# A change to a kernel

A Trainium2 kernel in raw Bass. Each change is traced through the code before it is run; then its result is given, and at the end why.

## The inputs

From the reference program:

~~~python
kernel_name = 'mk_adj_preln_d2_adj_r2_aa3cb6'
~~~

The reference program's inputs, by name, type and shape:

~~~text
x: float32 [128, 128, 128]
adj: float32 [128, 128]
L0_gnn_W1: float32 [128, 128]
L0_gnn_b1: float32 [128]
L0_gnn_W2: float32 [128, 128]
L0_gnn_b2: float32 [128]
L1_gnn_Wg0: float32 [128, 128]
L1_gnn_bg0: float32 [128]
L1_gnn_Wg1: float32 [128, 128]
L1_gnn_bg1: float32 [128]
L1_gnn_Wih: float32 [4, 512, 128]
L1_gnn_Whh: float32 [4, 512, 128]
L1_gnn_bih: float32 [4, 512]
L1_gnn_bhh: float32 [4, 512]
~~~

## The kernel

This version passes the check below. Parts that the changes do not touch are left out, as marked.

~~~python
from contextlib import ExitStack
import concourse.bass as bass
from concourse import mybir
F32 = mybir.dt.float32
ALU = mybir.AluOpType
ACT = mybir.ActivationFunctionType
AX_X = mybir.AxisListType.X
N = 128
F = 16
LEAF = 16
LEVELS = 4
SPLITS = [[64], [32, 96], [16, 48, 80, 112]]
LANES = 2 * LEVELS
QR_SWEEPS = 16
DEFLATE = 8.0 * 2.0 ** -24
QR_EPS2 = (2.0 ** -24) ** 2
TINY = 1e-30
REGULAR = 1e-12
REFINES = 3
BATCH, D = 128, 128
GB = 4
STREAMS = 4
ROUNDS = BATCH // (GB * STREAMS)
GW = GB * D
SKIPS = 4
LN_EPS = 1e-5
GATE_I, GATE_F, GATE_G, GATE_O = range(4)
TWIST = N // 2
HALF = GW // 2
GROUPS = BATCH // GB
RING = 8
FIRST = ROUNDS // 2 * STREAMS * GB
CELLS = [(1, 0, 0, N // 2), (1, 0, N // 2, N // 2)] + [(p, j, 0, N // p) for p in range(2, SKIPS + 1) for j in range(p)]
class Tally:
    def __init__(self, sem, base=0):
        self.sem, self.base, self.n = sem, base, 0
    def did(self, ins):
        ins.then_inc(self.sem, 1)
        self.n += 1
        return self.n
    def last(self, eng):
        eng.wait_ge(self.sem, self.base + self.n)
def build(nc, t_in, out):
    with ExitStack() as ctx:
        def sb(name, shape, dt=F32):
            return ctx.enter_context(nc.sbuf_tensor(name, shape, dt))
        def sem(name):
            return ctx.enter_context(nc.semaphore(name))
        banks = [ctx.enter_context(nc.psum_tensor(f"bank{i}", [128, 512], F32)) for i in range(8)]
# ... lines 50 to 57 left out
        A = sb("A", [N, N])
        uB = sb("uB", [N, 2, N])
        UC = sb("UC", [N, N, 3])
        Um = UC[:, :, 2]
        wB = sb("wB", [N, N])
        sc = sb("sc", [N, 64])
        h_neg = sb("h_neg", [N, 1])
        hB = sb("hB", [N, N])
        eB = sb("eB", [N, N])
        dB = sb("dB", [N, N])
        m = [sb(f"m{i}", [N, N]) for i in range(10)]
        PV = sb("PV", [N, 8 * GW])
        RC = sb("RC", [N, N * LANES])
        BIG = sb("BIG", [N, 8 * GW])
        leaf = sb("leaf", [N, 8 * LEAF + 64])
        half = sb("half", [N, 1])
        leaf3 = sb("leaf3", [N, 17 * LEAF])
        leaf2 = sb("leaf2", [N, 7 * LEAF])
        U = sb("U", [N, N])
        UT = sb("UT", [N, N])
        QT = sb("QT", [N, N])
        cnt = sb("cnt", [N, F])
        XG = sb("XG", [N, F])
        r32 = sb("r32", [N, F])
        r32b = sb("r32b", [N, F])
        D4 = sb("D4", [N, LEVELS, N])
        EV = sb("EV", [N, LEVELS, N])
        wrow = sb("wrow", [N, 6, N])
        V4 = sb("V4", [N, LEVELS, N])
        lam4 = sb("lam4", [N, LEVELS])
        X = sb("X", [N, BATCH, D])
        stats = sb("stats", [N, BATCH, 6])
        ln = sb("ln", [N, 4, BATCH])
        wT = sb("wT", [N, 2, SKIPS, 4 * D])
        adjT = sb("adjT", [N, N])
        bias_nat = sb("bias_nat", [4 * SKIPS, 2, D])
        ahead = sb("ahead", [N, STREAMS * GW])
        act_scratch = sb("act_scratch", [N, 1])
        bias = sb("bias", [N, 4 * SKIPS])
        W1, W2, Wg0, Wg1 = sb("W1", [N, D]), sb("W2", [N, D]), sb("Wg0", [N, D]), sb("Wg1", [N, D])
        b1 = sb("b1", [N, 1])
        b2B, bg0B, bg1B = sb("b2B", [N, D]), sb("bg0B", [N, D]), sb("bg1B", [N, D])
        G0 = sb("G0", [N, N])
        spare = sb("spare", [N, 16 * GW])
        w_nat = spare[:, 0:2 * SKIPS * 4 * D].rearrange("n (c p g h) -> n c p g h", c=2, p=SKIPS, g=4)
        X_CHUNKS = 4
# ... lines 104 to 116 left out
        def per_stream(name):
            return [sem(f"{name}{i}") for i in range(STREAMS)]
# ... lines 119 to 125 left out
        PARTS = sum(2 for _, j, _, _ in CELLS if j)
        MIX, LIN, ZED, CONV, CELL = range(5)
        TURN = CELL + len(CELLS)
        ORDER = [(LIN, i) for i in range(STREAMS)]             + [(n, i) for slot in range(ZED, TURN + 1) for pair, n in (((0, 1), slot), ((2, 3), slot - 1))
               for i in pair if n > LIN] + [(TURN + 1, i) for i in range(STREAMS)] + [(TURN, i) for i in (2, 3)]
        NORM_AT = [c for c, (p, j, _, _) in enumerate(CELLS) if p > 2 and j][:GB]
        adj_in = sem("adj_in")
        consts = sem("consts")
        v_ = sem("v_")
# ... lines 135 to 162 left out
        STEPS = N - 1
        ST, DEN, SGE1, SGE, K3, NHP, PT, R, ACOL = range(10, 19)
        MU = 8
        HUM, HU, HV, HG = range(20, 24)
        def two_sigma(k):
            return sc[:, 24 + k % 2:25 + k % 2]
        def sign(k):
            return sc[:, 26 + k % 2:27 + k % 2]
        def half_x(k):
            return sc[:, 28 + k % 2:29 + k % 2]
        def live(k):
            return slice(k + 1, N)
        def S_(i):
            return sc[:, i:i + 1]
        LP = slice(0, 1)
# ... lines 178 to 186 left out
        det, fresh, length, shrink, lift = (leaf3[LP, 11 * LEAF + c * (LEAF + 1):11 * LEAF + (c + 1) * (LEAF + 1)]
                                            for c in range(5))
# ... lines 189 to 199 left out
        QP = [ahead[:, (6 + c) * N:(7 + c) * N] for c in range(2)]
        QL = [ahead[:, (8 + c) * N:(9 + c) * N] for c in range(2)]
        DOUBLINGS = 6
        diag3 = BIG[:, 5 * GW:5 * GW + 3 * N]
        def squares_done(e):
            return 5 if e == 1 else 2 * e + 2
        def sum_done(e):
            return 2 * e + 5 if e < DOUBLINGS else 2 * DOUBLINGS + 4
        def powers_kept(e):
            return 6 if e == 1 else 3 * e + (2 if e < DOUBLINGS else 1)
        def sum_kept(e):
            return 2 if e == 0 else 3 * e + (6 if e < DOUBLINGS - 1 else 5 if e < DOUBLINGS else 3)
        def batches(v):
            return v.rearrange("p (b t) -> p b t", b=GB)
        def nodes(v):
            return v.rearrange("p (n b) -> p n b", b=GB)
        def window(v, p, j, w0, nw):
            first = w0 * p + j
            return nodes(v)[:, first:first + (nw - 1) * p + 1:p, :]
        bank = [[banks[2 * i + c % 2][:] for c in range(4)] for i in range(STREAMS)]
        def gate(i, q, T):
            return banks[2 * i + (q in (GATE_F, GATE_O))][:, HALF * (q in (GATE_G, GATE_O)):][:, 0:T]
        x_dram = t_in["x"].rearrange("b n d -> n b d")
        out_dram = out.rearrange("b n d -> n b d")
        STAT_LAG = 2
        def stat_at(k):
            return max(0, k - STAT_LAG) + sum(k > 10 * (e + 1) for e in range(BATCH - STEPS + STAT_LAG))
        @block.sync
        def _(sp):
# ... lines 229 to 237 left out
            for t, name in ((b2B, "L0_gnn_b2"), (bg0B, "L1_gnn_bg0"), (bg1B, "L1_gnn_bg1")):
                sp.dma_start(t[:], t_in[name].rearrange("(a d) -> a d", a=1).to_broadcast([N, D])).then_inc(weights_in, 16)
            sp.dma_start(b1[:], t_in["L0_gnn_b1"].rearrange("(d a) -> d a", a=1)).then_inc(weights_in, 16)
            for c, name in enumerate(("L1_gnn_bih", "L1_gnn_bhh")):
# ... lines 242 to 253 left out
        def _(pool):
# ... lines 255 to 272 left out
            S = lambda i, n=1: sg[:, i:i + n]
            PAR, NEG1, HALF, P_, OG = 0, 2, 4, 14, 18
            q = Tally(pool_q)
            def op(ins):
                q.did(ins)
                q.last(pool)
# ... lines 279 to 282 left out
            TT = nc.gpsimd.tensor_tensor
            TS = nc.gpsimd.tensor_scalar
            def go(ins):
                return q.did(ins)
            SQ, SE = pick[:, 1, 0:1], pick[:, 2, 0:1]
# ... lines 288 to 300 left out
            for k in range(QR_SWEEPS):
# ... lines 302 to 320 left out
                go(TS(S(OG), T0, 0.0, 2.0, ALU.is_ge, ALU.mult))
                pool.wait_ge(pool_q, n_p)
                op(TS(S(P_), S(P_), R_, TINY, ALU.add, ALU.add))
                op(TT(S(P_), S(P_), S(HALF), ALU.pow))
# ... lines 325 to 340 left out
                for i in range(1, LEAF):
# ... lines 342 to 349 left out
                    if i == 5:
                        go(TT(span8[:, 7:LEAF], span4[:, 7:LEAF], span4[:, 3:LEAF - 4], ALU.mult))
                    pool.wait_ge(pool_q, max(n_det, n_tail))
                n_len = go(TT(fresh[:, 1:], det[:, 1:], det[:, 1:], ALU.mult))
                go(TT(prod, det[:, 0:LEAF], det[:, 1:], ALU.mult))
# ... lines 355 to 380 left out
            nc.gpsimd.tensor_tensor(ln[:, 2, FIRST:BATCH], ln[:, 1, FIRST:BATCH],
                                    half[:].to_broadcast([N, BATCH - FIRST]), ALU.pow).then_inc(last_dev, 1)
        @block.scalar
        def _(act):
            act.wait_ge(rs_in, 1)
            nc.scalar.activation(m[5][:], m[4][:], ACT.Sqrt).then_inc(rs_out, 1)
            def x_statistics(b):
                total, lower, at = ln[:, 0, b:b + 1], ln[:, 3, b:b + 1], X[:, b, :]
                if b % (BATCH // X_CHUNKS) == 0:
                    act.wait_ge(x_in[b // (BATCH // X_CHUNKS)], 16)
                nc.scalar.activation(QP[0], at, ACT.Copy, accum_out=total).then_inc(stats_done, 1)
                act.wait_ge(stats_done, 3 * b + 1)
                nc.scalar.activation(lower, total, ACT.Copy, scale=-1.0 / D).then_inc(stats_done, 1)
                act.wait_ge(stats_done, 3 * b + 2)
                nc.scalar.activation(QP[1], at, ACT.Square, bias=lower,
                                     accum_out=ln[:, 1, b:b + 1]).then_inc(stats_done, 1)
            for k in range(STEPS):
# ... lines 398 to 400 left out
                nc.scalar.activation(half_x(k), banks[7][:, 0:1], ACT.Abs, scale=0.5).then_inc(sigma_ready, 1)
                nc.scalar.activation(S_(ST), banks[7][:, 1:2], ACT.Copy, bias=TINY).then_inc(sigma_ready, 1)
                act.wait_ge(a_ready, k + 1)
                nc.scalar.activation(S_(ACOL), A[:, t:t + 1], ACT.Copy, scale=below[:, t:t + 1]).then_inc(acol_ready, 1)
# ... lines 405 to 446 left out
            def turn_norm(g):
                for b in range(GB):
                    at = slice(g * GB + b, g * GB + b + 1)
                    ins = nc.scalar.activation(hs[g % STREAMS][:, b * D:(b + 1) * D], X[:, g * GB + b, :],
                                               ACT.Relu, bias=ln[:, 3, at], scale=ln[:, 2, at])
                ins.then_inc(normed, 1)
            def turn_keep(g):
                act.wait_ge(turned_h, g + 1)
                nc.scalar.activation(hT[g % 2], banks[g % 2][:], ACT.Copy).then_inc(h_kept, 1)
            def first_keep(g):
                act.wait_ge(first_ready, g + 1)
                nc.scalar.activation(X[:, g * GB:(g + 1) * GB, :], batches(banks[4 + g % 2][:]),
                                     ACT.Copy).then_inc(first_kept, 1)
# ... lines 460 to 468 left out
            def batch(it, i, b):
                return it * (STREAMS * GB) + (i * GB + b)
            def normalize(it, i, b, done):
                at = bass.ds(batch(it, i, b), 1)
                ins = nc.scalar.activation(hs[i][:, b * D:(b + 1) * D], X[:, at, :].rearrange("p b d -> p (b d)"),
                                           ACT.Relu, bias=ln[:, 3, at], scale=ln[:, 2, at])
                if b == GB - 1:
                    ins.then_inc(done[i], 1)
# ... lines 477 to 488 left out
            def gates(it, c, i, qs):
                p, j, _, nw = CELLS[c]
                T = GB * nw
                for q in qs:
                    if q == GATE_F and j == 0:
                        continue
                    at = (p - 1) * 4 + q
                    last = nc.scalar.activation(gate_out[q][i][:, 0:T], gate(i, q, T),
                                                ACT.Tanh if q == GATE_G else ACT.Sigmoid, bias=bias[:, at:at + 1])
                if q == GATE_F:
                    last.then_inc(acts_ready[i], 1)
            def cell_tanh(it, c, i):
                T = GB * CELLS[c][3]
                act.wait_ge(cell_ready[i], it * len(CELLS) + c + 1)
                nc.scalar.activation(tS[i][:, 0:T], cS[i][:, 0:T], ACT.Tanh).then_inc(tanh_ready[i], 1)
            def second_layer(it, more):
# ... lines 505 to 507 left out
                for n, i in ORDER:
# ... lines 509 to 512 left out
                    elif CELL <= n < TURN:
                        act.wait_ge(gates_ready[i], it * len(CELLS) + c + 1)
                        gates(it, c, i, (GATE_I, GATE_G, GATE_F))
                    if waiting:
# ... lines 517 to 530 left out
        B = [b[:, 0:N] for b in banks]
        M = [x[:] for x in m]
        @block.tensor
        def _(pe):
            n = [0]
            def mms(*jobs):
                n[0] += 1
                pe.wait_ge(to_pe, n[0])
                for j in jobs:
                    if len(j) == 2:
                        last = nc.tensor.transpose(j[0], j[1], ident[:, 0:N])
                    else:
                        last = nc.tensor.matmul(j[0], j[1], j[2], start=True, stop=True)
                last.then_inc(from_pe, 1)
# ... lines 545 to 571 left out
            for e in range(1, DOUBLINGS + 2):
                up, low = (QA, Q1) if e == 1 else (QP[(e - 1) % 2], QL[(e - 1) % 2])
                pe.wait_ge(q_act, powers_kept(e - 1) if e > 1 else 3)
                if e < DOUBLINGS:
                    nc.tensor.matmul(B[3], low, up, start=True, stop=True)
# ... lines 577 to 597 left out
            K = 4 * SKIPS
# ... lines 599 to 608 left out
            def turn(g):
                pe.wait_ge(normed, g + 1)
                if g >= 2:
                    pe.wait_ge(h_kept, g - 1)
                for b in range(GB):
                    last = nc.tensor.transpose(banks[g % 2][:, b * D:(b + 1) * D], hs[g % STREAMS][:, b * D:(b + 1) * D],
                                               ident[:, 0:N])
                last.then_inc(turned_h, 1)
            def first_product(g):
                pe.wait_ge(h_kept, g + 1)
                if g >= 2:
                    pe.wait_ge(first_kept, g - 1)
                for b in range(GB):
                    last = nc.tensor.matmul(banks[4 + g % 2][:, b * D:(b + 1) * D], hT[g % 2][:, b * D:(b + 1) * D], W1[:],
                                            start=True, stop=True)
                last.then_inc(first_ready, 1)
# ... lines 625 to 630 left out
            def also(*jobs):
                for j in jobs:
                    last = nc.tensor.matmul(j[0], j[1], j[2], start=True, stop=True)
                last.then_inc(from_pe, 1)
# ... lines 635 to 674 left out
            def mix(it, i, later):
                pe.wait_ge(h1_ready[i], it + 1)
                if later:
                    pe.wait_ge(acts_ready[i], it * len(CELLS))
                for b in range(GB):
                    last = nc.tensor.matmul(bank[i][0][:, b * N:(b + 1) * N], hs[i][:, b * D:(b + 1) * D], adjT[:],
                                            start=True, stop=True)
                last.then_inc(mix_ready[i], 1)
            def turn_back(it, i):
                pe.wait_ge(hidden_ready[i], it * len(CELLS) + len(CELLS))
                for b in range(GB):
                    last = nc.tensor.transpose(bank[i][1][:, b * D:(b + 1) * D], nodes(HS[i])[:, :, b],
                                               ident[:, 0:N])
                last.then_inc(turned_ready[i], 1)
            def lin(it, i):
                pe.wait_ge(mix_kept[i], it + 1)
                nc.tensor.matmul(bank[i][2], Wg0[:], mixS[i], start=True, stop=True).then_inc(lin_ready[i], 1)
            def zed(it, i):
                pe.wait_ge(y_ready[i], it + 1)
                for b in range(GB):
                    last = nc.tensor.matmul(bank[i][3][:, b * D:(b + 1) * D], yS[i][:, b * N:(b + 1) * N], Wg1[:],
                                            start=True, stop=True)
                last.then_inc(z_ready[i], 1)
            def conv(it, i):
                pe.wait_ge(z_kept[i], it + 1)
                for b in range(GB):
                    last = nc.tensor.matmul(bank[i][0][:, b * N:(b + 1) * N], zS[i][:, b * D:(b + 1) * D], adjT[:],
                                            start=True, stop=True)
                last.then_inc(conv_ready[i], 1)
            def cell(it, c, i):
                p, j, w0, nw = CELLS[c]
                T = GB * nw
# ... lines 707 to 710 left out
                elif j == 0:
                    pe.wait_ge(hidden_ready[i], it * len(CELLS) + c)
                else:
                    pe.wait_ge(tanh_ready[i], it * len(CELLS) + c)
                early = [q for q in todo if q in (GATE_I, GATE_F)]
                for q in early:
                    last = nc.tensor.matmul(gate(i, q, T), wT[:, 0, p - 1, q * D:(q + 1) * D], xt,
                                            start=True, stop=(j == 0))
                if j:
                    pe.wait_ge(hidden_ready[i], it * len(CELLS) + c)
                    for q in early:
                        last = nc.tensor.matmul(gate(i, q, T), wT[:, 1, p - 1, q * D:(q + 1) * D],
# ... lines 723 to 752 left out
        def _(dve):
            t = Tally(v_)
            V = nc.vector
            asked, answered = [0], [0]
            def op(ins):
                t.did(ins)
                t.last(dve)
            def ask(ins):
                ins.then_inc(to_pe, 1)
                asked[0] += 1
                answered[0] += 1
                dve.wait_ge(from_pe, answered[0])
            def S(i, n=1):
                return sc[:, i:i + n]
            def total(dst, a, b, alu=ALU.add, junk=None):
                op(V.tensor_tensor_reduce(out=(m[9][:] if junk is None else junk), in0=a, in1=b, scale=1.0, scalar=0.0,
                                          op0=ALU.mult, op1=alu, accum_out=dst))
            I = ident[:, 0:N]
# ... lines 771 to 782 left out
            op(V.tensor_scalar(M[3], M[1], 0.0, None, ALU.is_gt))
            V.tensor_scalar(M[4], M[1], TINY, None, ALU.max).then_inc(rs_in, 1)
            dve.wait_ge(rs_in, 1)
            dve.wait_ge(rs_out, 1)
# ... lines 787 to 803 left out
            def step(ins):
                h.did(ins)
                return h.n
            def householder(k, before):
# ... lines 808 to 829 left out
                n_mu = step(V.tensor_scalar(S(MU, 2), UC[:, k, 0:2], u_t, None, ALU.mult))
                dve.wait_ge(hv, n_h)
                dve.wait_ge(u_ready, k + 1)
                dve.wait_ge(acol_ready, k + 1)
# ... lines 834 to 858 left out
                following = prepare(k + 1) if k + 1 < STEPS else None
                dve.wait_ge(hv, max(n_a, n_wb))
                V.scalar_tensor_tensor(out=A[:, live(k)], in0=wB[:, live(k)], scalar=S(HU), in1=A[:, live(k)],
                                       op0=ALU.mult, op1=ALU.add).then_inc(a_ready, 1)
                return following
            def prepare(k):
                dve.wait_ge(x_ready, k + 1)
                n_sge1 = step(V.tensor_scalar(S(SGE1), ident[:, N:N + 1], 0.0, 0.5, ALU.is_ge, ALU.subtract))
                step(V.tensor_tensor(UC[:, k, 1:2], ident[:, N:N + 1], below[:, k + 1:k + 2], ALU.mult))
                dve.wait_ge(hv, n_sge1)
                return step(V.tensor_tensor(S(SGE), S(SGE1), ident[:, k + 1:k + 2], ALU.mult))
# ... lines 870 to 886 left out
            def go(ins):
                return t.did(ins)
            def tell(ins):
                ins.then_inc(to_pe, 1)
                asked[0] += 1
                answered[0] += 1
                return answered[0]
            def also():
                answered[0] += 1
                return answered[0]
            def hear(answer):
                dve.wait_ge(from_pe, answer)
            def told():
                dve.wait_ge(to_pe, asked[0])
            rows = tell(V.tensor_tensor(M[2], A[:], I, ALU.mult))
            op(V.scalar_tensor_tensor(out=QH, in0=hB[:], scalar=-1.0, in1=below[:, 0:N], op0=ALU.mult, op1=ALU.mult))
            hear(rows)
            n_dB = go(V.tensor_copy(dB[:], B[3]))
            V.tensor_tensor(Q1, B[4], QH, ALU.mult).then_inc(q_in, 1)
            def variance(r):
                st = stats[:].rearrange("p b s -> p s b")[:, :, r]
                mean, var, off = ln[:, 0, r], ln[:, 1, r], ln[:, 3, r]
                op(V.tensor_tensor(mean, st[:, 1, :], st[:, 4, :], ALU.subtract))
                op(V.tensor_tensor(off, mean, mean, ALU.mult))
                op(V.tensor_tensor(var, st[:, 2, :], st[:, 5, :], ALU.add))
                op(V.scalar_tensor_tensor(out=var, in0=off, scalar=D / 4.0, in1=var, op0=ALU.mult, op1=ALU.add))
                op(V.tensor_tensor(mean, st[:, 1, :], st[:, 4, :], ALU.add))
                V.tensor_scalar(var, var, 1.0 / D, LN_EPS, ALU.mult, ALU.add).then_inc(ln_var, 1)
            def inverse(r):
                mean, var, inv, off = (ln[:, c, r] for c in range(4))
                op(V.reciprocal(inv, inv))
                op(V.tensor_tensor(off, inv, inv, ALU.mult))
                op(V.tensor_tensor(off, off, var, ALU.mult))
                op(V.tensor_scalar(off, off, -0.5, 1.5, ALU.mult, ALU.add))
                op(V.tensor_tensor(inv, off, inv, ALU.mult))
                V.scalar_tensor_tensor(out=off, in0=mean, scalar=-0.5, in1=inv, op0=ALU.mult, op1=ALU.mult)\
                    .then_inc(ln_done, 1)
            dve.wait_ge(stats_done, 3 * BATCH)
            V.tensor_scalar(ln[:, 1, :], ln[:, 1, :], 1.0 / D, LN_EPS, ALU.mult, ALU.add).then_inc(ln_var, 1)
            LO, HI, H1, H2, LAM = 18, 19, 33, 34, 35
            n_e = go(V.scalar_tensor_tensor(out=M[0], in0=eB[:], scalar=-1.0, in1=eB[:], op0=ALU.mult, op1=ALU.max))
            n_E = go(V.tensor_copy(EV[:], eB[:].unsqueeze(1).to_broadcast([N, LEVELS, N])))
            dve.wait_ge(v_, n_dB)
            n_D = go(V.tensor_copy(D4[:], dB[:].unsqueeze(1).to_broadcast([N, LEVELS, N])))
            dve.wait_ge(v_, n_e)
            go(V.tensor_copy(M[1][:, 0:1], M[0][:, 0:1]))
            n_1 = go(V.tensor_tensor(M[1][:, 1:N], M[0][:, 1:N], M[0][:, 0:N - 1], ALU.add))
            n_2 = go(V.tensor_tensor(M[2], eB[:], eB[:], ALU.mult))
            dve.wait_ge(v_, n_1)
            n_3 = go(V.tensor_tensor(M[3], dB[:], M[1], ALU.subtract))
            n_4 = go(V.tensor_tensor(M[4], dB[:], M[1], ALU.add))
            dve.wait_ge(v_, n_2)
            go(V.tensor_scalar(M[2], M[2], TINY, -1.0, ALU.max, ALU.mult))
            dve.wait_ge(v_, n_3)
            go(V.tensor_reduce(S(LO), M[3], AX_X, ALU.min))
            dve.wait_ge(v_, n_4)
            n_h = go(V.tensor_reduce(S(HI), M[4], AX_X, ALU.max))
            def pairs(v, l):
                w = N >> l
                return v[:, w - 1:N - 1].rearrange("p (g s) -> p g s", s=w)
            dve.wait_ge(v_, n_E)
            for l in range(1, LEVELS):
                go(V.tensor_tensor(pairs(D4[:, l, :], l)[:, :, 0:2], pairs(D4[:, l, :], l)[:, :, 0:2],
                                   pairs(M[0], l)[:, :, 0:1].to_broadcast([N, 2 ** l - 1, 2]), ALU.subtract))
                go(V.memset(pairs(EV[:, l, :], l)[:, :, 0:1], 0.0))
            dve.wait_ge(v_, n_h)
            n_h = go(V.tensor_scalar(S(H1), S(HI), S(LO), 1.001 / (N * F), ALU.subtract, ALU.mult))
            for l in range(LEVELS - 1):
                w = N >> (l + 1)
                left, right = slice(w - 1, N, 2 * w), slice(w, N, 2 * w)
                go(V.memset(wrow[:, l, left], 1.0))
                n_s = go(V.tensor_scalar(wrow[:, l, right], eB[:, left], 0.0, -2.0, ALU.is_ge, ALU.mult))
                go(V.tensor_scalar(wrow[:, 3 + l, left], M[0][:, left], 2.0 ** 0.5, None, ALU.mult))
                go(V.tensor_scalar(wrow[:, 3 + l, right], M[0][:, left], 2.0 ** 0.5, None, ALU.mult))
                if l == 0:
                    dve.wait_ge(v_, n_h)
                    n_h = go(V.scalar_tensor_tensor(out=S(LO), in0=S(H1), scalar=-0.5, in1=S(LO),
                                                    op0=ALU.mult, op1=ALU.add))
                dve.wait_ge(v_, n_s)
                go(V.tensor_scalar(wrow[:, l, right], wrow[:, l, right], 1.0, None, ALU.add))
            t.last(dve)
            op(V.tensor_scalar(XG[:], grid[:], S(H1), S(LO), ALU.mult, ALU.add))
            dve.wait_ge(ln_var, 1)
            dve.wait_ge(ln_dev, 1)
            off, var, inv, shift = (ln[:, c, :] for c in range(4))
            op(V.reciprocal(inv, inv))
            op(V.tensor_tensor(off, inv, inv, ALU.mult))
            op(V.tensor_tensor(off, off, var, ALU.mult))
            op(V.tensor_scalar(off, off, -0.5, 1.5, ALU.mult, ALU.add))
            op(V.tensor_tensor(inv, off, inv, ALU.mult))
            V.tensor_tensor(shift, shift, inv, ALU.mult).then_inc(ln_done, 1)
            pivots = PV[:, 0:N * F]
            PV3 = pivots.rearrange("p (i f) -> p i f", f=F)
            def sturm(sem):
                op(V.tensor_tensor(PV3, dB[:].unsqueeze(2).to_broadcast([N, N, F]),
                                   XG[:].unsqueeze(1).to_broadcast([N, N, F]), ALU.subtract))
                s = Tally(sem)
                ends = [(r32, range(0, TWIST), 1), (r32b, range(N - 1, TWIST, -1), -1)]
                told = [0, 0]
                for n in range(TWIST):
                    for e, (r, rows, _) in enumerate(ends):
                        if n < len(rows):
                            if n:
                                dve.wait_ge(sem, told[e])
                            told[e] = s.did(V.reciprocal(r[:], PV3[:, rows[n], :]))
                    for e, (r, rows, way) in enumerate(ends):
                        if n < len(rows):
                            i = rows[n]
                            if i + way == TWIST and e == 0:
                                dve.wait_ge(sem, s.n)
                            else:
                                dve.wait_ge(sem, told[e])
                            told[e] = s.did(V.scalar_tensor_tensor(
                                out=PV3[:, i + way, :], in0=r[:], scalar=M[2][:, min(i, i + way):min(i, i + way) + 1],
                                in1=PV3[:, i + way, :], op0=ALU.mult, op1=ALU.add))
                s.last(dve)
                part = [pivots[:, c * N * F // 4:(c + 1) * N * F // 4] for c in range(4)]
                n_p = [go(V.tensor_scalar(part[c], part[c], 0.0, None, ALU.is_lt)) for c in range(2)]
                for c in range(2):
                    dve.wait_ge(v_, n_p[c])
                    n_p[c] = go(V.scalar_tensor_tensor(out=part[c], in0=part[2 + c], scalar=0.0, in1=part[c],
                                                       op0=ALU.is_lt, op1=ALU.add))
                dve.wait_ge(v_, n_p[1])
                op(V.tensor_tensor(part[0], part[0], part[1], ALU.add))
                op(V.tensor_reduce(cnt[:], part[0].rearrange("p (i f) -> p f i", f=F), AX_X, ALU.add))
            sturm(st1)
            below_j = [BIG[:, c * N:(c + 1) * N] for c in range(2)]
            n_b = [go(V.tensor_scalar(below_j[c], iota_f[:], cnt[:, c:c + 1], None, ALU.is_ge)) for c in range(2)]
            for f in range(2, F):
                c = f % 2
                dve.wait_ge(v_, n_b[c])
                ins = V.scalar_tensor_tensor(out=below_j[c], in0=iota_f[:], scalar=cnt[:, f:f + 1], in1=below_j[c],
                                             op0=ALU.is_ge, op1=ALU.add)
                if f < F - 2:
                    n_b[c] = go(ins)
                else:
                    ins.then_inc(stv, 1)
            hear(also())
            op(V.tensor_scalar(S(LAM), banks[6][:, 0:1], 1.0, S(H1), ALU.subtract, ALU.mult))
            op(V.tensor_tensor(S(LAM), S(LAM), S(LO), ALU.add))
            op(V.tensor_scalar(S(H2), S(H1), 1.0 / F, None, ALU.mult))
            op(V.tensor_scalar(XG[:], iota_f[:, 0:F], S(H2), S(LAM), ALU.mult, ALU.add))
            sturm(st2)
            op(V.tensor_scalar(cnt[:], cnt[:], iota_p[:], None, ALU.is_le))
            op(V.tensor_reduce(S(9), cnt[:], AX_X, ALU.add))
            op(V.tensor_scalar(S(9), S(9), 0.5, S(H2), ALU.subtract, ALU.mult))
            op(V.tensor_tensor(S(LAM), S(LAM), S(9), ALU.add))
            op(V.tensor_copy(lam4[:], S(LAM).to_broadcast([N, LEVELS])))
# ... lines 1035 to 1039 left out
            GAM, ONE, DOWN, UP, ZD, ZU = (BIG[:, c * GW:(c + 1) * GW].rearrange("p (l n) -> p l n", l=LEVELS)
                                          for c in range(6))
            TWO = [slice(0, 2), slice(2, 4)]
            LEAST, NORM, INV = 56, 20, 24
            def twisted(sem):
# ... lines 1045 to 1083 left out
                for h in TWO:
                    dve.wait_ge(v_, n_a[h.start])
                    n_a[h.start] = go(V.tensor_reduce(S(LEAST + h.start, 2), ONE[:, h, :], AX_X, ALU.min))
                for h in TWO:
                    n_u[h.start] = go(V.tensor_tensor(UP[:, h, :], EV[:, h, :], fore[1][:, h, :], ALU.mult))
                for l in range(LEVELS):
                    dve.wait_ge(v_, n_a[l // 2 * 2])
                    n_o[l] = go(V.tensor_scalar(ONE[:, l, :], ONE[:, l, :], S(LEAST + l), None, ALU.is_le))
                for l in range(LEVELS):
                    dve.wait_ge(v_, max(n_o[l], n_u[l // 2 * 2]))
                    n_zd[l] = go(V.tensor_tensor_scan(ZD[:, l, :], DOWN[:, l, :], ONE[:, l, :], 0.0, ALU.mult, ALU.add))
                    n_zu[l] = go(V.tensor_tensor_scan(ZU[:, l, ::-1], UP[:, l, ::-1], ONE[:, l, ::-1], 0.0,
# ... lines 1096 to 1112 left out
            CC, ZZ, LINKED, LF, SIGN, LFA, LFB, PARITY, TEST = 44, 47, 37, 50, 54, 55, 40, 36, 38
# ... lines 1114 to 1133 left out
            for r in range(REFINES):
# ... lines 1135 to 1164 left out
                n_l = go(V.tensor_tensor(M[6], B[1], M[7], ALU.mult))
                dve.wait_ge(v_, n_l)
                n_s = go(V.tensor_tensor_reduce(out=M[8], in0=M[6], in1=I, scale=1.0, scalar=0.0,
                                                op0=ALU.mult, op1=ALU.add, accum_out=S(52)))
# ... lines 1169 to 1199 left out
                elif final:
# ... lines 1201 to 1203 left out
                    n_p = go(V.tensor_copy(S(PARITY), banks[7][:, 0:1]))
                    dve.wait_ge(v_, n_p)
                    go(V.scalar_tensor_tensor(out=S(SIGN), in0=S(LFB), scalar=S(PARITY), in1=S(LFA),
                                              op0=ALU.mult, op1=ALU.add))
                    dve.wait_ge(v_, n_a)
                    op(V.scalar_tensor_tensor(out=M[9], in0=banks[0][:, N:2 * N], scalar=S(PARITY), in1=M[9],
                                              op0=ALU.mult, op1=ALU.add))
# ... lines 1211 to 1225 left out
            n_r = go(V.tensor_scalar(M[2], M[2], 0.0, -2.0, ALU.is_gt, ALU.mult))
            dve.wait_ge(v_, n_c)
            n_c = go(V.tensor_scalar(S(53), S(53), 0.0, -2.0, ALU.is_gt, ALU.mult))
            dve.wait_ge(v_, n_r)
            V.scalar_tensor_tensor(out=U[:], in0=M[2], scalar=1.0, in1=M[0], op0=ALU.add, op1=ALU.mult).then_inc(eig_done, 1)
            dve.wait_ge(v_, n_c)
            op(V.tensor_scalar(S(53), S(53), 1.0, None, ALU.add))
            V.tensor_scalar(UT[:], M[1], S(53), None, ALU.mult).then_inc(eig_done, 1)
            dve.wait_ge(eig_done, 2)
            dve.wait_ge(w_kept, 2 * SKIPS + 3)
            def group(it, i):
                return bass.ds(it * (STREAMS * GB) + i * GB, GB)
            def statistics(it, i):
                dve.wait_ge(x1_ready[i], it + 1)
                for b in range(GB):
                    at = it * (STREAMS * GB) + i * GB + b
                    V.bn_stats(stats[:, at, :], X[:, at, :]).then_inc(stats_done, 1)
            for it in range(ROUNDS):
# ... lines 1244 to 1253 left out
                for i in range(STREAMS):
                    dve.wait_ge(out_ready[i], it + 1)
                    V.tensor_tensor(batches(z0S[i]), batches(bank[i][(3 * it + 1) % 2]),
                                    b2B[:].unsqueeze(1).to_broadcast([N, GB, D]), ALU.add).then_inc(out_kept[i], 1)
                if 0 < it < ROUNDS - 2:
                    statistics(it - 1, 2)
# ... lines 1260 to 1266 left out
            def cell(it, c, i):
                p, j, _, nw = CELLS[c]
                T = GB * nw
                dve.wait_ge(acts_ready[i], it * len(CELLS) + c + 1)
                if j == 0:
                    V.tensor_tensor(cS[i][:, 0:T], gI[i][:, 0:T], gG[i][:, 0:T], ALU.mult).then_inc(cell_ready[i], 1)
                    return
                parts = it * PARTS + sum(2 for _, jj, _, _ in CELLS[:c] if jj)
                V.tensor_tensor(gI[i][:, 0:T], gI[i][:, 0:T], gG[i][:, 0:T], ALU.mult).then_inc(cell_part[i], 1)
                V.tensor_tensor(gF[i][:, 0:T], gF[i][:, 0:T], cS[i][:, 0:T], ALU.mult).then_inc(cell_part[i], 1)
                dve.wait_ge(cell_part[i], parts + 2)
                V.tensor_tensor(cS[i][:, 0:T], gI[i][:, 0:T], gF[i][:, 0:T], ALU.add).then_inc(cell_ready[i], 1)
            def hidden(it, c, i):
                p, j, w0, nw = CELLS[c]
                T = GB * nw
                dve.wait_ge(tanh_ready[i], it * len(CELLS) + c + 1)
                if j < p - 1:
                    V.tensor_tensor(hS[i][:, 0:T], gO[i][:, 0:T], tS[i][:, 0:T], ALU.mult).then_inc(hidden_ready[i], 1)
                else:
                    V.tensor_tensor(window(HS[i], p, j, w0, nw), nodes(gO[i][:, 0:T]), nodes(tS[i][:, 0:T]),
                                    ALU.mult).then_inc(hidden_ready[i], 1)
            def keep_mix(it, i):
                dve.wait_ge(mix_ready[i], it + 1)
                V.tensor_copy(mixS[i], bank[i][0]).then_inc(mix_kept[i], 1)
            def residual(it, i):
                dve.wait_ge(turned_ready[i], it + 1)
                V.tensor_tensor(X[:, group(it, i), :], X[:, group(it, i), :], batches(bank[i][1]),
                                ALU.add).then_inc(sum_ready[i], 1)
            def last_statistics(n, i):
                late = {CELL + 3: 3, CELL + 5: 2, CELL + 6: 1}
                if n in late:
                    statistics(ROUNDS - late[n], i)
                elif (n, i) == (CELL + 8, 3):
                    dve.wait_ge(stats_done, 4 * BATCH)
                    variance(slice(FIRST, BATCH))
                elif (n, i) == (CELL + 10, 3):
                    dve.wait_ge(ln_var, 3)
                    dve.wait_ge(last_dev, 1)
                    inverse(slice(FIRST, BATCH))
            def second_layer(it, more, extra=None):
                waiting = None
                for n, i in ORDER:
                    if n == LIN:
                        dve.wait_ge(lin_ready[i], it + 1)
                        V.tensor_tensor(batches(linS[i]), batches(bank[i][2]),
                                        G0[:].unsqueeze(1).to_broadcast([N, GB, N]), ALU.add).then_inc(lin_kept[i], 1)
                    elif n == ZED:
                        dve.wait_ge(z_ready[i], it + 1)
                        V.tensor_tensor(batches(zS[i]), batches(bank[i][3]),
                                        bg1B[:].unsqueeze(1).to_broadcast([N, GB, D]), ALU.add).then_inc(z_kept[i], 1)
                    elif n == CONV:
                        dve.wait_ge(conv_ready[i], it + 1)
                        V.tensor_scalar(nodes(HS[i]).rearrange("p n b -> p b n"), batches(bank[i][0]), 0.0, None,
                                        ALU.max).then_inc(H_ready[i], 1)
                    elif CELL <= n < TURN:
                        cell(it, n - CELL, i)
# ... lines 1323 to 1339 left out
_INS = ['x', 'adj', 'L0_gnn_W1', 'L0_gnn_b1', 'L0_gnn_W2', 'L0_gnn_b2', 'L1_gnn_Wg0', 'L1_gnn_bg0', 'L1_gnn_Wg1',
        'L1_gnn_bg1', 'L1_gnn_Wih', 'L1_gnn_Whh', 'L1_gnn_bih', 'L1_gnn_bhh']
_OUTS = [((BATCH, N, D), 'float32')]
def kernel(**inputs):
# ... lines 1344 to 1349 left out
    for name in _INS:
        a = _np.ascontiguousarray(inputs[name])
        arrays[f"in_{name}"] = a
        args[name] = nc.dram_tensor(f"in_{name}", a.shape, _mybir.dt.from_np(a.dtype), kind="ExternalInput").ap()
    o = nc.dram_tensor("out_0", _OUTS[0][0], F32, kind="ExternalOutput").ap()
# ... lines 1355 to 1358 left out
~~~

## The check

Each version is built for the chip and then run in the instruction-level simulator with its race detector on. The run must end, and the outputs must be finite and agree with the reference within bounds. A version can fail by a data race, a semaphore race, a deadlock, NaN or inf, wrong values, a read of memory that it has not written, or a refusal by the build. The simulator fills memory that was never written with NaN and refuses most reads of bytes that still belong to an earlier tile. The race detector takes semaphore waits and drains, with what follows from them, as order. Queue order serves between TensorE's matmuls and transposes, except in the row-tile case below; on another engine it does not order a compute instruction's write after an earlier compute instruction's read, whatever the distance. It also counts as data races, when nothing orders them, two engines on one PSUM bank and 32-partition quadrant, reads included; two matmuls from different row tiles of one tiling mode into one bank and quadrant; and two Pool instructions in which different Q7 cores both read or both write the same 16 partitions, the cores being counted from each operand's start partition. A wait on an engine's compute instruction covers its earlier compute instructions. Most reads of SBUF or PSUM bytes last written under another tensor's name are refused, padding included.

## Change 1, to the kernel above

~~~diff
--- before.py
+++ after.py
@@ -25,7 +25,6 @@
 SKIPS = 4
 LN_EPS = 1e-5
 GATE_I, GATE_F, GATE_G, GATE_O = range(4)
-TWIST = N // 2
 HALF = GW // 2
 GROUPS = BATCH // GB
 RING = 8
@@ -78,8 +77,6 @@
         QT = sb("QT", [N, N])
         cnt = sb("cnt", [N, F])
         XG = sb("XG", [N, F])
-        r32 = sb("r32", [N, F])
-        r32b = sb("r32b", [N, F])
         D4 = sb("D4", [N, LEVELS, N])
         EV = sb("EV", [N, LEVELS, N])
         wrow = sb("wrow", [N, 6, N])
@@ -923,7 +920,8 @@
                     .then_inc(ln_done, 1)
             dve.wait_ge(stats_done, 3 * BATCH)
             V.tensor_scalar(ln[:, 1, :], ln[:, 1, :], 1.0 / D, LN_EPS, ALU.mult, ALU.add).then_inc(ln_var, 1)
-            LO, HI, H1, H2, LAM = 18, 19, 33, 34, 35
+            LO, HI, H1, H2, LAM, SCALE = 18, 19, 33, 34, 35, 42
+            DS, MS = M[5], M[6]
             n_e = go(V.scalar_tensor_tensor(out=M[0], in0=eB[:], scalar=-1.0, in1=eB[:], op0=ALU.mult, op1=ALU.max))
             n_E = go(V.tensor_copy(EV[:], eB[:].unsqueeze(1).to_broadcast([N, LEVELS, N])))
             dve.wait_ge(v_, n_dB)
@@ -951,6 +949,8 @@
                 go(V.memset(pairs(EV[:, l, :], l)[:, :, 0:1], 0.0))
             dve.wait_ge(v_, n_h)
             n_h = go(V.tensor_scalar(S(H1), S(HI), S(LO), 1.001 / (N * F), ALU.subtract, ALU.mult))
+            dve.wait_ge(v_, n_h)
+            go(V.tensor_scalar(S(SCALE), S(H1), N * F / (8 * 1.001), 1e-12, ALU.mult, ALU.max))
             for l in range(LEVELS - 1):
                 w = N >> (l + 1)
                 left, right = slice(w - 1, N, 2 * w), slice(w, N, 2 * w)
@@ -962,6 +962,7 @@
                     dve.wait_ge(v_, n_h)
                     n_h = go(V.scalar_tensor_tensor(out=S(LO), in0=S(H1), scalar=-0.5, in1=S(LO),
                                                     op0=ALU.mult, op1=ALU.add))
+                    go(V.reciprocal(S(SCALE), S(SCALE)))
                 dve.wait_ge(v_, n_s)
                 go(V.tensor_scalar(wrow[:, l, right], wrow[:, l, right], 1.0, None, ALU.add))
             t.last(dve)
@@ -975,40 +976,95 @@
             op(V.tensor_scalar(off, off, -0.5, 1.5, ALU.mult, ALU.add))
             op(V.tensor_tensor(inv, off, inv, ALU.mult))
             V.tensor_tensor(shift, shift, inv, ALU.mult).then_inc(ln_done, 1)
-            pivots = PV[:, 0:N * F]
-            PV3 = pivots.rearrange("p (i f) -> p i f", f=F)
+            go(V.tensor_scalar(DS, dB[:], S(SCALE), None, ALU.mult))
+            op(V.tensor_scalar(MS, M[2], S(SCALE), S(SCALE), ALU.mult, ALU.mult))
+            PAIRS = N // 2
+            step_of = PV[:].rearrange("p (b r c f) -> p b r c f", r=2, c=2, f=F)
+            det = BIG[:, 0:N * F].rearrange("p (b r f) -> p b r f", r=2, f=F)
+            DS2, MS2 = (v.rearrange("p (b r) -> p b r", r=2) for v in (DS, MS))
+            UPPER, LOWER = slice(0, PAIRS // 2), slice(PAIRS // 2, PAIRS)
+            go(V.memset(step_of[:, 0, 1, 1, :], 0.0))
+            go(V.tensor_copy(step_of[:, 1:PAIRS // 2, 1, 1, :],
+                             MS[:, 1:N // 2 - 2:2].unsqueeze(2).to_broadcast([N, PAIRS // 2 - 1, F])))
+            go(V.tensor_copy(step_of[:, LOWER, 1, 1, :],
+                             MS[:, N // 2 + 1:N:2].unsqueeze(2).to_broadcast([N, PAIRS // 2, F])))
+            term = [M[7][:, e * 4 * F:(e + 1) * 4 * F].rearrange("p (r c f) -> p r c f", r=2, c=2) for e in range(2)]
+            size = [M[8][:, e * 2 * F:(e + 1) * 2 * F].rearrange("p (r f) -> p r f", r=2) for e in range(2)]
+            XS = M[8][:, 4 * F:5 * F]
+            ends_meet = M[8][:, 5 * F:7 * F].rearrange("p (r f) -> p r f", r=2)
+            other = M[8][:, 7 * F:8 * F]
+            RESCALED = (10, 21)
             def sturm(sem):
-                op(V.tensor_tensor(PV3, dB[:].unsqueeze(2).to_broadcast([N, N, F]),
-                                   XG[:].unsqueeze(1).to_broadcast([N, N, F]), ALU.subtract))
+                op(V.tensor_scalar(XS, XG[:], S(SCALE), None, ALU.mult))
+                points = XS.unsqueeze(1).to_broadcast([N, PAIRS // 2, F])
+                for half_of, one in ((UPPER, 0), (LOWER, 1)):
+                    go(V.tensor_tensor(det[:, half_of, 0, :], DS2[:, half_of, 1 - one:2 - one].to_broadcast([N, PAIRS // 2, F]),
+                                       points, ALU.subtract))
+                    n_a = go(V.tensor_tensor(step_of[:, half_of, 1, 0, :],
+                                             DS2[:, half_of, one:one + 1].to_broadcast([N, PAIRS // 2, F]),
+                                             points, ALU.subtract))
+                dve.wait_ge(v_, n_a)
+                n_a = go(V.tensor_tensor(step_of[:, :, 0, 0, :], det[:, :, 0, :], step_of[:, :, 1, 0, :], ALU.mult))
+                go(V.tensor_tensor(step_of[:, :, 0, 1, :], det[:, :, 0, :], step_of[:, :, 1, 1, :], ALU.mult))
+                dve.wait_ge(v_, n_a)
+                go(V.tensor_tensor(step_of[:, :, 0, 0, :], step_of[:, :, 0, 0, :],
+                                   MS2[:, :, 0:1].to_broadcast([N, PAIRS, F]), ALU.add))
+                t.last(dve)
                 s = Tally(sem)
-                ends = [(r32, range(0, TWIST), 1), (r32b, range(N - 1, TWIST, -1), -1)]
-                told = [0, 0]
-                for n in range(TWIST):
-                    for e, (r, rows, _) in enumerate(ends):
-                        if n < len(rows):
-                            if n:
-                                dve.wait_ge(sem, told[e])
-                            told[e] = s.did(V.reciprocal(r[:], PV3[:, rows[n], :]))
-                    for e, (r, rows, way) in enumerate(ends):
-                        if n < len(rows):
-                            i = rows[n]
-                            if i + way == TWIST and e == 0:
-                                dve.wait_ge(sem, s.n)
-                            else:
-                                dve.wait_ge(sem, told[e])
-                            told[e] = s.did(V.scalar_tensor_tensor(
-                                out=PV3[:, i + way, :], in0=r[:], scalar=M[2][:, min(i, i + way):min(i, i + way) + 1],
-                                in1=PV3[:, i + way, :], op0=ALU.mult, op1=ALU.add))
+                ends = [range(0, PAIRS // 2), range(PAIRS - 1, PAIRS // 2 - 1, -1)]
+                told = [s.did(V.tensor_copy(det[:, rows[0], :, :], step_of[:, rows[0], :, 0, :])) for rows in ends]
+                for n in range(1, PAIRS // 2):
+                    for e, rows in enumerate(ends):
+                        dve.wait_ge(sem, told[e])
+                        told[e] = s.did(V.tensor_tensor(term[e], step_of[:, rows[n], :, :, :],
+                                                        det[:, rows[n - 1], :, :].unsqueeze(1).to_broadcast([N, 2, 2, F]),
+                                                        ALU.mult))
+                    for e, rows in enumerate(ends):
+                        dve.wait_ge(sem, told[e])
+                        told[e] = s.did(V.tensor_tensor(det[:, rows[n], :, :], term[e][:, :, 0, :], term[e][:, :, 1, :], ALU.add))
+                    if n in RESCALED:
+                        for e, rows in enumerate(ends):
+                            dve.wait_ge(sem, told[e])
+                            now = det[:, rows[n], :, :]
+                            told[e] = s.did(V.scalar_tensor_tensor(out=size[e], in0=now, scalar=-1.0, in1=now,
+                                                                   op0=ALU.mult, op1=ALU.max))
+                        for e in range(2):
+                            dve.wait_ge(sem, told[e])
+                            told[e] = s.did(V.scalar_tensor_tensor(out=size[e][:, 0, :], in0=size[e][:, 0, :], scalar=TINY,
+                                                                   in1=size[e][:, 1, :], op0=ALU.add, op1=ALU.add))
+                        for e in range(2):
+                            dve.wait_ge(sem, told[e])
+                            told[e] = s.did(V.reciprocal(size[e][:, 0, :], size[e][:, 0, :]))
+                        for e, rows in enumerate(ends):
+                            dve.wait_ge(sem, told[e])
+                            now = det[:, rows[n], :, :]
+                            told[e] = s.did(V.tensor_tensor(now, now, size[e][:, 0:1, :].to_broadcast([N, 2, F]), ALU.mult))
                 s.last(dve)
-                part = [pivots[:, c * N * F // 4:(c + 1) * N * F // 4] for c in range(4)]
-                n_p = [go(V.tensor_scalar(part[c], part[c], 0.0, None, ALU.is_lt)) for c in range(2)]
-                for c in range(2):
-                    dve.wait_ge(v_, n_p[c])
-                    n_p[c] = go(V.scalar_tensor_tensor(out=part[c], in0=part[2 + c], scalar=0.0, in1=part[c],
-                                                       op0=ALU.is_lt, op1=ALU.add))
-                dve.wait_ge(v_, n_p[1])
-                op(V.tensor_tensor(part[0], part[0], part[1], ALU.add))
-                op(V.tensor_reduce(cnt[:], part[0].rearrange("p (i f) -> p f i", f=F), AX_X, ALU.add))
+                upper, lower = PAIRS // 2 - 1, PAIRS // 2
+                n_m = go(V.tensor_tensor(ends_meet, det[:, upper, :, :], det[:, lower, :, :], ALU.mult))
+                n_o = go(V.tensor_tensor(other, det[:, upper, 0, :], det[:, lower, 1, :], ALU.mult))
+                lead, odd, even = (step_of[:, :, 0, 0, :], step_of[:, :, 0, 1, :], step_of[:, :, 1, 0, :])
+                n_l = go(V.tensor_scalar(lead, det[:, :, 0, :], 0.0, None, ALU.is_lt))
+                go(V.tensor_scalar(even[:, 0:PAIRS:PAIRS - 1, :], det[:, 0:PAIRS:PAIRS - 1, 1, :], 0.0, None, ALU.is_lt))
+                n_m = go(V.scalar_tensor_tensor(out=ends_meet[:, 0, :], in0=ends_meet[:, 1, :],
+                                                scalar=MS[:, N // 2 - 1:N // 2], in1=ends_meet[:, 0, :],
+                                                op0=ALU.mult, op1=ALU.add))
+                n_o = go(V.tensor_scalar(other, other, 0.0, None, ALU.is_lt))
+                n_c = go(V.scalar_tensor_tensor(out=odd, in0=det[:, :, 1, :], scalar=0.0, in1=lead,
+                                                op0=ALU.is_lt, op1=ALU.not_equal))
+                go(V.scalar_tensor_tensor(out=even[:, 1:lower, :], in0=det[:, 1:lower, 1, :], scalar=0.0,
+                                          in1=lead[:, 0:upper, :], op0=ALU.is_lt, op1=ALU.not_equal))
+                n_e = go(V.scalar_tensor_tensor(out=even[:, lower:PAIRS - 1, :], in0=det[:, lower:PAIRS - 1, 1, :], scalar=0.0,
+                                                in1=lead[:, lower + 1:PAIRS, :], op0=ALU.is_lt, op1=ALU.not_equal))
+                dve.wait_ge(v_, n_c)
+                n_c = go(V.scalar_tensor_tensor(out=odd[:, lower, :], in0=ends_meet[:, 0, :], scalar=0.0, in1=other,
+                                                op0=ALU.is_lt, op1=ALU.not_equal))
+                dve.wait_ge(v_, n_c)
+                sums = det[:, :, 0, :]
+                op(V.tensor_tensor(sums, odd, even, ALU.add))
+                for w in (PAIRS // 2, PAIRS // 4):
+                    op(V.tensor_tensor(sums[:, 0:w, :], sums[:, 0:w, :], sums[:, w:2 * w, :], ALU.add))
+                op(V.tensor_reduce(cnt[:], sums[:, 0:PAIRS // 4, :].rearrange("p b f -> p f b"), AX_X, ALU.add))
             sturm(st1)
             below_j = [BIG[:, c * N:(c + 1) * N] for c in range(2)]
             n_b = [go(V.tensor_scalar(below_j[c], iota_f[:], cnt[:, c:c + 1], None, ALU.is_ge)) for c in range(2)]
~~~

### Trace

1. Hunks in diff order.
 - `TWIST` is removed.
 - `r32` and `r32b` are removed; SBUF shrinks by 128 bytes per partition.
 - `SCALE` = sc column 42; `DS`, `MS` = M[5], M[6].
 - A `SCALE` instruction follows H1.
 - A reciprocal of `SCALE` follows the LO update at l = 0.
 - The sturm setup now takes all of `PV`, `BIG[:, 0:2048]`, M[7] and M[8].
 - `sturm` becomes a determinant recurrence over 64 row pairs, with two rescalings and a sign-change count. Semaphores are still st1/st2 and v_.

2. Removed names. The printed uses of `TWIST`, `r32` and `r32b` all lie in the old `sturm`, which is replaced. Parts of `twisted` are left out, so a use there is not guessed at.

3. SCALE. Call H1's count h. `dve.wait_ge(v_, n_h)` orders H1 before the SCALE instruction, which is count h+1. In the l = 0 trip come memset h+2, wrow right h+3, two more h+4 and h+5, a wait for h, LO h+6, then `V.reciprocal(S(SCALE), S(SCALE))` at h+7. Does anything wait for h+1 before h+7? No: the wait names h. The read follows its writer by queue order alone, with five Vector instructions between. It is a read after a write (and write after write), not a write after a read. This is carried forward as the main suspicion.

4. Value of SCALE. H1 = (HI-LO)·1.001/(N·F), so the product is (HI-LO)/8 and the reciprocal 8/(HI-LO), floored at 1e-12 before inversion. Column 42 is written in this block, and the names printed later (LFB at 40, CC at 44) do not cover it. `t.last(dve)` after the loop orders SCALE ahead of `DS`, `MS` and `XS`.

5. Setup shapes. `PV` has 8·512 = 4096 = 64·2·2·16 elements; `det` has 64·2·16 = 2048. `MS[:, 1:N // 2 - 2:2]` gives columns 1..61, 31 of them, matching pairs 1..31. `MS[:, 65:128:2]` gives 32, matching LOWER. `op(... MS ...)` waits for DS and MS before these reads. M[7] holds two 64-wide terms; M[8] holds sizes in 0:64, XS in 64:80, ends_meet in 80:112 and other in 112:128. No overlap. All step_of bytes read in the loop are filled before it: [1,1] by the memset and copies, [1,0] by the `half_of` loop, [0,0] and [0,1] by the products; the det pair read in a trip is written by the two copies or by the previous trip.

6. Setup waits inside `sturm`. `op` on XS waits for every earlier v_ count. `dve.wait_ge(v_, n_a)` names the last of the four subtractions and so covers all four. The in-place addition waits for its product. `t.last(dve)` closes the block.

7. Recurrence semaphores. First come two copies, counts 1 and 2. At n = 1: term[0] waits 1, term[1] waits 2 (counts 3, 4); adds wait 3 and 4 (counts 5, 6). At n = 2 the term writes wait 5 and 6, so the adds that read the old terms have finished. At n = 10 each stage (size, sum, reciprocal, scaling) waits the same end's preceding count. The last trip n = 31 reaches pairs 31 and 32, and `s.last(dve)` covers all. No write follows an unordered read here.

8. Algebra. Upper pair b maps (p[2b], p[2b-1]) to (p[2b+2], p[2b+1]): row r=1 is (d[2b]-x, MS[2b-1]), and r=0 is ((d[2b+1]-x)(d[2b]-x)+MS[2b], (d[2b+1]-x)·MS[2b-1]). The code builds exactly this; pair 0 starts at (p2, p1). The lower half mirrors it with `one` = 1 and MS[2b+1]. MS[127] enters only pair 63's unused second column. The full determinant is p64·q64 + MS[63]·p63·q65, which is `ends_meet`, and its comparison sign is that of p64·q65, which is `other`. There are 64 odd and 64 even flags, 128 in all; sums fold 64 to 32 to 16 pairs, then reduce.

9. Range. Width 8 bounds diagonal differences at about 8. Between rescalings there are at most about 22 rows, so roughly 2^66 at most; fp32 holds it. TINY keeps the reciprocal finite. Positive scaling leaves signs alone.

10. Tail waits. In issue order: n_m, n_o, n_l, the even ends, then `ends_meet[:, 0, :]` reading the first n_m, `other` reading the first n_o, and `odd` reading `lead`. No wait stands between any of these. Each read comes four instructions after its writer, with three Vector instructions between; the even flags read `lead` later still. Is there also a write after an unordered read? `lead`, `odd` and `even` overwrite step_of bytes whose last readers are covered by `s.last`. `other` and `ends_meet` are rewritten only by instructions that read their own producer's value. The closer dependence, n_c to `odd[:, lower, :]` with two instructions between, does have `dve.wait_ge(v_, n_c)`, and that covers the first n_m and n_o; the next wait covers n_e and everything before sums.

11. The second call. `cnt`, below_j and BIG: `hear(also())` stands after the PE answer, before the XG update and the second `sturm`, so det may overwrite BIG. M[5] and M[6] stay unchanged between the calls in printed lines. Operands are SBUF fp32 with at most three free dimensions, three only in `tensor_tensor`, legal for VectorE.

12. The open question is whether steps 3 and 10 are races. The Trainium skill states that the drain alone does not make an adjacent same-engine read after a write safe, but that one intervening Vector instruction removed the staleness it measured. The stated check denies queue order to a write after an earlier read at any distance; the unwaited pairs here are all reads after writes at four or more places, and every write after a read is waited for. That settles the values, and leaves the detector's view of such pairs uncertain.

13. Weighing. Nothing found makes values wrong, reads unwritten bytes or hangs. The riskiest accesses are the in-place reciprocal of SCALE and the reads of `ends_meet`, `other` and `lead`; intervening Vector instructions order them, while the short-distance one keeps `dve.wait_ge(v_, n_c)`. If the detector wants a semaphore there too, a data race at the reciprocal comes first. A pass is forecast, narrowly.

Verdict before the run: it passes the check (chance of passing: 57 in 100).

### Result

The version failed with a data race.

~~~text
RaceCondition: Single-core race (core 0)
READ(sc) without proper synchronization with prior op WRITE(sc) which is DVE instruction #2600, but this READ is only synchronized with DVE instructions through #2599.
Prior Instruction I-14233 : DVE TensorScalarPtr wait:S[v_]>=47 out=[dt.float32@sc_set+42:[[64, 128], [1, 1]]] in=[dt.float32@sc_set+33:[[64, 128], [1, 1]], 255.74425574425578, 0.000000000001] op0=AluOpType.mult reverse0=False op1=AluOpType.max reverse1=False apply_transpose=False is_tensor_scalar_addr=False is_scalar_tensor_tensor=False is_tensor_tensor_scan=False negate_second_output=False  update:S[v_]++1
Current Instruction I-14240 : DVE Reciprocal out=[dt.float32@sc_set+42:[[64, 128], [1, 1]]] in=[dt.float32@sc_set+42:[[64, 128], [1, 1]]]  update:S[v_]++1
~~~

## Trying a fix

Step 3 found it: I-14233 is the v_ count h+1 write of `sc` column 42, I-14240 the reciprocal, and the l = 0 wait names only h. That wait must name h+1. Step 10 lists the same slip for `ends_meet`, `other` and `lead`; one wait for `n_l` covers them.

~~~diff
--- before.py
+++ after.py
@@ -951,5 +951,5 @@
             n_h = go(V.tensor_scalar(S(H1), S(HI), S(LO), 1.001 / (N * F), ALU.subtract, ALU.mult))
             dve.wait_ge(v_, n_h)
-            go(V.tensor_scalar(S(SCALE), S(H1), N * F / (8 * 1.001), 1e-12, ALU.mult, ALU.max))
+            n_h = go(V.tensor_scalar(S(SCALE), S(H1), N * F / (8 * 1.001), 1e-12, ALU.mult, ALU.max))
             for l in range(LEVELS - 1):
                 w = N >> (l + 1)
@@ -1047,4 +1047,5 @@
                 n_l = go(V.tensor_scalar(lead, det[:, :, 0, :], 0.0, None, ALU.is_lt))
                 go(V.tensor_scalar(even[:, 0:PAIRS:PAIRS - 1, :], det[:, 0:PAIRS:PAIRS - 1, 1, :], 0.0, None, ALU.is_lt))
+                dve.wait_ge(v_, n_l)
                 n_m = go(V.scalar_tensor_tensor(out=ends_meet[:, 0, :], in0=ends_meet[:, 1, :],
                                                 scalar=MS[:, N // 2 - 1:N // 2], in1=ends_meet[:, 0, :],
~~~

The existing l = 0 wait now covers H1 and SCALE before the reciprocal. In the tail, `n_l` follows both meeting products, so its wait covers all three producers; the later `n_c` waits cover the rest. Neither edit adds an increment, and both counts are already issued, so no deadlock comes with them. The remaining risk is a use of the enlarged `PV`, `BIG` or M[5] to M[8] ranges in left-out lines, which the first race may have hidden. Chance of passing: 82 in 100.

The patched version passed the check.

The run bears out the stated cause: with both waits in place, the race is gone and no second fault shows. The patch cures it by ordering the reads after their writers. The LO update now waits for SCALE as well, which it does not need. The tail wait was not tested alone, so its need is unproven by a run, and the patched version was not run on a chip.

## Why change 1 failed

The rule that decides is in the check: waits and drains, with what follows from them, count as order, and between one engine's compute instructions queue order serves only for TensorE's matmuls and transposes, except in the row-tile case. A Vector read therefore needs a wait or a drain, or what follows from one, that covers its Vector writer, however many Vector instructions stand between.

Before the change there was no SCALE, the LO update waited for H1's count, and the old tail waited for each `n_p` before reading it.

A chip is probably not harmed. The Trainium skill (VectorE: DVE Perf Modes) reports that one intervening Vector instruction removed the stale read in the cases measured. This is a measurement, not a guarantee, and this pair was not run on a chip.

The trace in hindsight. Steps 3 and 10 found the unwaited reads, and step 3's recount holds. Step 12 went wrong. It took the skill's remark that one intervening Vector instruction removes staleness as settling the values, which do not decide a race here, and left "the detector's view of such pairs uncertain". It read the check's clause about a write after an earlier read as leaving reads after writes open.

The check's text grants queue order to TensorE alone and names no distance at which a Vector read after a write is exempt. The same block shows the practice: `dve.wait_ge(v_, n_s)` precedes the read of `wrow[:, l, right]`, although two or more instructions lie between.

Step 13 then ranked a certain fault as a possible one. Its statement that "intervening Vector instructions order them" is false under this check, since no wait covers the writers of those reads. The tail reads of step 10 are of the same kind, though no run reported them; the patched version orders them with `dve.wait_ge(v_, n_l)`.

To carry over. When a Vector instruction is added that reads a value written a few instructions earlier, compare the writer's count with the largest count already waited for. If no wait or drain, nor what follows from one, covers the writer, this check reports a race even with five Vector instructions between.
